# A change to a kernel

A Trainium2 kernel in raw Bass. Each change is traced through the code before it is run; then its result is given, and at the end why.

## The inputs

From the reference program:

~~~python
kernel_name = 'mk_flamingo_gated_d1_seqx_r4_b3d528'
~~~

The reference program's inputs, by name, type and shape:

~~~text
x: float32 [4, 512, 256]
ctx_1024: float32 [4, 512, 256]
g_xattn: float32 [1]
g_ffn: float32 [1]
L0_xattn_W_kv: float32 [256, 512]
L0_xattn_W_q: float32 [256, 256]
L0_xattn_W_proj: float32 [256, 256]
L0_xattn_b_proj: float32 [256]
L0_ffn_gate_w: float32 [8, 256]
L0_ffn_w_up: float32 [8, 768, 256]
L0_ffn_w_down: float32 [8, 256, 384]
L0_ffn_sg_gate: float32 [384, 256]
L0_ffn_sg_up: float32 [384, 256]
L0_ffn_sg_down: float32 [256, 384]
~~~

## The kernel

This version passes the check below. Parts that the changes do not touch are left out, as marked.

~~~python
from contextlib import ExitStack
import concourse.bass as bass
import numpy as np
from concourse import mybir
P = 128
F32, BF16, I32, U32 = mybir.dt.float32, mybir.dt.bfloat16, mybir.dt.int32, mybir.dt.uint32
ALU = mybir.AluOpType
ACT = mybir.ActivationFunctionType
AX = mybir.AxisListType
B, T, D = 4, 512, 256
N = B * T
NT = N // P
TB = T // P
DC = D // P
H, HD = 16, 16
HG = 4
NG = H // HG
UNITS = B * NG
VW = 32
E, HALF, FFN = 8, 384, 768
FC = HALF // P
TOPK = 2
MAX_BLOCKS = (TOPK * N + E * (P - 1)) // P
EPS = 1e-5
K_RUNS = ((0, 1, 2), (0,), (0, 1))
Q_RUNS = ((0, 1), (0, 1, 2), (0,))
PROJECT_AT = (0, 2, 4, 6, 12, 14)
assert 2 * len(PROJECT_AT) == NT - TB
QK_ORDER = [(a, b) for b in range(B) for a in (1, 0)]
OUTS = 2 * (H // 4) + 1
K_PARTS, Q_PARTS = sum(K_RUNS, ()), sum(Q_RUNS, ())
assert sorted(zip(K_PARTS, Q_PARTS)) == [(i, j) for i in range(3) for j in range(3 - i)]
KROWS = len(K_PARTS) * HD
MROWS = 3
LOADS = len(K_RUNS) + len(Q_RUNS) + 1
def build(nc, x, ctxT, g_xattn, g_ffn, w_kv, w_q, w_proj, b_proj, gateT, w_upT, w_downT, out):
    qk_parts = nc.dram_tensor("qk_parts", (2, B, NG, 3, HD * HG, T), BF16, kind="Internal").ap()
    v_rows = nc.dram_tensor("v_rows", (B, P, TB, H * VW), F32, kind="Internal").ap()
    x_slots = nc.dram_tensor("x_slots", (MAX_BLOCKS * P, D), F32, kind="Internal").ap()
    y_slots = nc.dram_tensor("y_slots", (MAX_BLOCKS * P, D), F32, kind="Internal").ap()
    x_dram = x.rearrange("b (t p) d -> p (b t) d", p=P)
    out_dram = out.rearrange("b (t p) d -> p (b t) d", p=P)
    with ExitStack() as ctx:
        def sb(name, shape, dt=F32):
            return ctx.enter_context(nc.sbuf_tensor(name, shape, dt))
        def sem(name):
            return ctx.enter_context(nc.semaphore(name))
        x_sb = sb("x_sb", [P, NT, D])
        rows = sb("rows", [P, NT, D])
        xnT = sb("xnT", [P, DC, N])
        ctx_region = sb("ctx_region", [P, DC * N])
        ctx_sb = ctx_region[:, :].rearrange("p (c n) -> p c n", c=DC)
        probs = ctx_region[:, :].rearrange("p (s n) -> p s n", n=T)
        up_region = sb("up_region", [P, (E + 1) * DC * FFN])
        w_up = up_region[:, :].rearrange("p (e c f) -> p e c f", e=E + 1, c=DC)
        dn_region = sb("dn_region", [P, (E + 1) * FC * D])
        w_dn = dn_region[:, :].rearrange("p (e f n) -> p e f n", e=E + 1, f=FC)
        part_words = B * 2 * 3 * DC * T // 2
        parts = up_region[:, 0:part_words].bitcast(BF16).rearrange("p (b a j c n) -> p b a j c n", b=B, a=2, j=3, c=DC)
        resid = dn_region[:, 0:2 * DC * T].rearrange("p (a c n) -> p a c n", a=2, c=DC)
        v_sb = dn_region[:, 2 * DC * T:2 * DC * T + 2 * TB * H * VW].rearrange(
            "p (s k h w) -> p s k h w", s=2, k=TB, h=H)
        unit_words = 2 * 4 * HG * T // 2 + 4 * TB * HG * VW
        unit_region = sb("unit_region", [P, unit_words])
        k_unit = unit_region[:, 0:4 * HG * T // 2].bitcast(BF16).rearrange("p (s h n) -> p s h n", s=4, h=HG)
        q_unit = unit_region[:, 4 * HG * T // 2:4 * HG * T].bitcast(BF16).rearrange(
            "p (s h n) -> p s h n", s=4, h=HG)
        v_unit = unit_region[:, 4 * HG * T:unit_words].rearrange("p (s k c) -> p s k c", s=4, k=TB)
        attnT = xnT[:, :, N - T:N - T + 2 * P].rearrange("p c (s n) -> p s c n", s=2)
        used = [0]
        def work(words, pattern, **sizes):
            a = used[0]
            used[0] += words
            assert used[0] <= unit_words
            return unit_region[:, a:a + words].rearrange(pattern, **sizes)
        sh_gate = work(FC * T, "p (f n) -> p f n", f=FC)
        sh_hT = work(FC * T, "p (f n) -> p f n", f=FC)
        blk_x = work(2 * D, "p (s d) -> p s d", s=2)
        blk_xT = work(2 * D, "p (s c n) -> p s c n", s=2, c=DC)
        blk_gate = work(HALF, "p f -> p f")
        blk_h = work(HALF, "p f -> p f")
        blk_hT = work(HALF, "p (f n) -> p f n", f=FC)
        blk_y = work(2 * D, "p (s d) -> p s d", s=2)
        logits = work(NT * E, "p (t e) -> p t e", t=NT)
# ... lines 85 to 88 left out
        GB = 3
        got = work(GB * 2 * D, "p (s k d) -> p s k d", s=GB, k=2)
        wq_sb = sb("wq_sb", [P, DC, D])
        wkv_sb = sb("wkv_sb", [P, DC, 2 * D])
        wp_sb = sb("wp_sb", [P, DC, D])
        gate_sb = sb("gate_sb", [P, DC, E])
        bias_sb = sb("bias_sb", [P, D])
        gates = sb("gates", [P, 2])
        tanh_g = sb("tanh_g", [P, 2])
        eps_sb = sb("eps_sb", [P, 1])
        ident = sb("ident", [P, P])
        stats = sb("stats", [P, NT, 6])
        mean_var = sb("mean_var", [P, NT, 2])
# ... lines 102 to 111 left out
        before = sb("before", [P, P], BF16)
# ... lines 113 to 127 left out
        block_e = sb("block_e", [P, MAX_BLOCKS])
        block_ei = sb("block_ei", [P, MAX_BLOCKS], I32)
        slot_f = sb("slot_f", [P, 2, NT])
        slot_i = sb("slot_i", [P, 2, NT], I32)
        pexp = sb("pexp", [P, 2, NT])
        wsel = sb("wsel", [P, 2, NT])
        ps = [ctx.enter_context(nc.psum_tensor(f"ps{i}", [P, 4, 512], F32)) for i in range(2)]
        def bank(i, n=1):
            return ps[i // 4][:, i % 4, :] if n == 1 else ps[i // 4][:, i % 4:i % 4 + n, :]
        x_in = [sem(f"x_in{b}") for b in range(B)]
        ctx_in = [sem(f"ctx_in{b}") for b in range(B)]
        w_attn_in, wq_in = sem("w_attn_in"), sem("wq_in")
        small_in = sem("small_in")
        const_step = sem("const_step")
        ident_done = sem("ident_done")
        tanh_done = sem("tanh_done")
        bias_done = sem("bias_done")
        ones_rows = sem("ones_rows")
        v_ones = sem("v_ones")
# ... lines 147 to 152 left out
        rowsT_ps = sem("rowsT_ps")
        rowsT_sb = sem("rowsT_sb")
        k_ps, v_ps, q_ps = sem("k_ps"), sem("v_ps"), sem("q_ps")
        high_done = sem("high_done")
# ... lines 157 to 177 left out
        atT_ps, atT_sb = sem("atT_ps"), sem("atT_sb")
        proj_ps = sem("proj_ps")
        x1_done = sem("x1_done")
# ... lines 181 to 207 left out
        def _(sp):
            for b in range(B):
                if b == 0:
                    sp.dma_start(wkv_sb[:, :, :], w_kv.rearrange("(c p) n -> p c n", p=P)).then_inc(w_attn_in, 16)
                sp.dma_start(ctx_sb[:, :, b * T:(b + 1) * T],
                             ctxT.rearrange("(c p) n -> p c n", p=P)[:, :, b * T:(b + 1) * T]).then_inc(ctx_in[b], 16)
                sp.dma_start(x_sb[:, b * TB:(b + 1) * TB, :], x_dram[:, b * TB:(b + 1) * TB, :]).then_inc(x_in[b], 16)
                if b == 0:
                    sp.dma_start(wq_sb[:, :, :], w_q.rearrange("(c p) n -> p c n", p=P)).then_inc(wq_in, 16)
            def load_unit(b, g):
                for a, dst, runs in ((1, k_unit, K_RUNS), (0, q_unit, Q_RUNS)):
                    row = 0
                    for run in runs:
                        n = len(run)
                        src = qk_parts[a, bass.ds(b, 1), g, 0:n, :, :].rearrange("a j (d h) n -> (a j d) (h n)", h=HG)
                        to = dst[row:row + n * HD, g, :, :].rearrange("p h n -> p (h n)")
                        sp.dma_start(to, src).then_inc(unit_in[g], 16)
                        row += n * HD
                src = v_rows[bass.ds(b, 1), :, :, g * HG * VW:(g + 1) * HG * VW].rearrange("a p k c -> p (a k) c")
                sp.dma_start(v_unit[:, g, :, :], src).then_inc(unit_in[g], 16)
            for n, (a, b) in enumerate(QK_ORDER):
                sp.wait_ge(low_done, n + 1)
                for g in range(NG):
                    half = P // 2 * (g % 2)
                    sp.dma_start(qk_parts[a, b, g, :, :, :].rearrange("j r n -> r j n"),
                                 parts[half:half + P // 2, b, a, :, g // 2, :]).then_inc(qkv_out[b], 16)
                if a == 1:
                    sp.wait_ge(v_done, b + 1)
# ... lines 236 to 243 left out
            def send_max(u, g):
                sp.wait_ge(nm_split, u + 1)
                for j in range(MROWS):
                    dst = q_unit[KROWS + j:KROWS + j + 1, g, :, :].rearrange("a h (t n) -> a (h t) n", n=P)
                    sp.dma_start(dst, nm_parts[:, j, :]).then_inc(nm_in[g], 16)
# ... lines 249 to 256 left out
            def load_block(j, s):
                sp.dma_start(blk_x[:, s, :], x_slots[bass.ds(j * P, P), :]).then_inc(bx_in[s], 16)
            def store_block(j, s):
                sp.wait_ge(by_sb, j + 1)
                sp.dma_start(y_slots[bass.ds(j * P, P), :], blk_y[:, s, :]).then_inc(by_out[s], 16)
# ... lines 262 to 268 left out
            def sp_block(j, s, load):
                if load:
                    sp.wait_ge(bxT_ps, j + 3)
                    load_block(j + 4, s)
                store_block(j, s)
            sp_block(0, 0, True)
            PAIRS = (MAX_BLOCKS - 5) // 2
# ... lines 276 to 280 left out
            for t in range(NT):
                sp.wait_ge(added, t + 1)
                sp.dma_start(out_dram[:, t, :], x_sb[:, t, :]).then_inc(out_done, 16)
            sp.wait_ge(out_done, 16 * NT)
        @block.gpsimd
        def _(pool):
            nc.gpsimd.memset(ident[:, :], 0.0).then_inc(const_step, 1)
            pool.wait_ge(const_step, 1)
            nc.gpsimd.affine_select(out=ident[:, :], in_=ident[:, :], compare_op=ALU.not_equal, fill=1.0, base=0,
# ... lines 290 to 316 left out
            for t in range(NT):
                pool.wait_ge(rows_done, t // TB + 1)
                nc.gpsimd.tensor_tensor(x_sb[:, t, :], x_sb[:, t, :], bias_sb[:, :], ALU.add).then_inc(resid_base, 1)
            pool.wait_ge(resid_base, NT)
            def split_max(u):
# ... lines 322 to 337 left out
            for t in range(NT):
                for k in range(TOPK):
                    pool.indirect_dma_start(
                        out=x_slots[:, :], out_offset=bass.IndirectOffsetOnAxis(ap=slot_i[:, k, t:t + 1], axis=0),
                        in_=rows[:, t, :], in_offset=None).then_inc(scattered, 16)
            for s in range(2):
                pool.wait_ge(by_out[s], 16 * ((MAX_BLOCKS + 1 - s) // 2))
# ... lines 345 to 353 left out
        def _(act):
            act.dma_start(gates[:, 0:1], g_xattn.partition_broadcast(P)).then_inc(small_in, 16)
            act.dma_start(gates[:, 1:2], g_ffn.partition_broadcast(P)).then_inc(small_in, 16)
            act.dma_start(bias_sb[:, :], b_proj.partition_broadcast(P)).then_inc(small_in, 16)
            act.dma_start(wp_sb[:, :, :], w_proj.rearrange("(c p) n -> p c n", p=P)).then_inc(small_in, 16)
            act.dma_start(gate_sb[:, :, :], gateT.rearrange("(c p) n -> p c n", p=P)).then_inc(small_in, 16)
            act.wait_ge(small_in, 16 * 5)
            nc.scalar.activation(tanh_g[:, :], gates[:, :], ACT.Tanh).then_inc(tanh_done, 1)
            def std_of(b, n):
                act.wait_ge(var_done, n)
                nc.scalar.activation(std[:, b * TB:(b + 1) * TB], mean_var[:, b * TB:(b + 1) * TB, 1], ACT.Sqrt,
                                     bias=eps_sb[:, 0:1]).then_inc(std_done, 1)
            def mid_part(n):
                a, b = QK_ORDER[n]
                act.wait_ge(resid_done, n + 1)
                nc.scalar.copy(parts[:, b, a, 1, :, :], resid[:, a, :, :]).then_inc(mid_done, 1)
            for b in range(B):
                std_of(b, b + 1)
            for b in range(B):
                act.wait_ge(rowsT_ps, b + 1)
                nc.scalar.copy(xnT[:, :, b * T:(b + 1) * T], bank(0, 2)).then_inc(rowsT_sb, 1)
                act.wait_ge(k_ps, b + 1)
                nc.scalar.copy(parts[:, b, 1, 0, :, :], bank(4, 2)).then_inc(high_done, 1)
                if b >= 1:
                    mid_part(2 * b - 1)
# ... lines 379 to 390 left out
            def load_expert(e):
                act.dma_start(w_up[:, bass.ds(e, 1), :, :].rearrange("p a c f -> p (a c) f"),
                              w_upT[bass.ds(e, 1), :, :].rearrange("a (c p) f -> p (a c) f", p=P)).then_inc(w_ffn_in, 16)
                act.dma_start(w_dn[:, bass.ds(e, 1), :, :].rearrange("p a c n -> p (a c) n"),
                              w_downT[bass.ds(e, 1), :, :].rearrange("a (c p) n -> p (a c) n", p=P)
                              ).then_inc(w_ffn_in, 16)
            def copy_max(u):
                if not isinstance(u, int) or u >= 1:
                    act.wait_ge(nm_split, u)
                act.wait_ge(nmT_ps, u + 1)
                nc.scalar.copy(nmT[:, :], bank(7)[0:HG * TB, 0:P]).then_inc(nmT_sb, 1)
            def copy_out(u, s):
                act.wait_ge(pv_done, u * TB + TB)
                nc.scalar.copy(o_sb[:, s, :], bank(6)).then_inc(o_done, 1)
            def exp_slot(u, g, first=False, more_max=True):
                for k in range(TB * HG):
                    kt = k // HG
                    if k % HG == 0 and not (first and kt < 2):
                        act.wait_ge(pv_done, u * TB + kt - 1)
                    act.wait_ge(score_ps, u * TB * HG + k + 1)
                    nc.scalar.activation(probs[:, k % 8, :], bank(4 + k % 2), ACT.Exp).then_inc(exp_done, 1)
                    if k == 3 and not first:
                        copy_out(u - 1, (g + 1) % 2)
                    if k == 4 and more_max:
                        copy_max(u + 1)
            copy_max(0)
# ... lines 417 to 422 left out
                        load_expert(b * 3 + r - 1)
                    exp_slot(b * NG + r, r % NG)
            act.dma_start(x_slots.rearrange("(j p) d -> p j d", p=P),
                          zeros[:, :].unsqueeze(1).to_broadcast([P, MAX_BLOCKS, D])).then_inc(zero_out, 16)
            for u in range(UNITS - 3, UNITS):
                exp_slot(u, u % NG, more_max=u + 1 < UNITS)
            copy_out(UNITS - 1, (UNITS - 1) % 2)
            def copy_rowsT(b):
                act.wait_ge(rowsT_ps, B + b + 1)
                nc.scalar.copy(xnT[:, 0, b * T:(b + 1) * T], bank(2))
                nc.scalar.copy(xnT[:, 1, b * T:(b + 1) * T], bank(5)).then_inc(rowsT_sb, 1)
            for b in range(B):
                std_of(b, B + b + 1)
            for b in range(B):
                copy_rowsT(b)
            act.wait_ge(route, 3)
            nc.scalar.activation(pexp[:, 1, :], pexp[:, 0, :], ACT.Exp).then_inc(pexp_done, 1)
            def shared_silu(i, f):
                act.wait_ge(sh_up_ps, FC * i + f + 1)
                if not isinstance(i, int) or i >= 1:
                    act.wait_ge(sh_hid, FC * i + f - FC + 1)
                nc.scalar.activation(sh_gate[:, f, :], bank(f), ACT.Silu).then_inc(sh_silu, 1)
            for f in range(FC):
                shared_silu(0, f)
            with act.Fori(1, B - 1) as i:
                for f in range(FC):
                    shared_silu(i, f)
            def block_silu(j, first=False):
                act.wait_ge(bup_ps, 2 * j + 1)
                if not first:
                    act.wait_ge(bhid, j)
                nc.scalar.activation(blk_gate[:, :], blk_gu_bank(j, 0), ACT.Silu).then_inc(bsilu, 1)
            def blk_gu_bank(j, which):
                return bank(2 * par[0] + which)[:, 0:HALF]
            def block_hT(j, first=False):
                act.wait_ge(bhT_ps, j + 1)
                if not first:
                    act.wait_ge(by_ps, j)
                nc.scalar.copy(blk_hT[:, :, :], bank(5)[:, 0:HALF].rearrange("p (f n) -> p f n", f=FC)
                               ).then_inc(bhT_sb, 1)
            par = [0]
# ... lines 464 to 479 left out
        def _(dve):
            nc.vector.memset(eps_sb[:, :], EPS)
            dve.sem_inc(attn_rows, 1)
            def ln_stats(b, n):
                for t in range(b * TB, (b + 1) * TB):
                    last = nc.vector.bn_stats(stats[:, t, :], x_sb[:, t, :])
                last.then_inc(stat_done, 1)
                dve.wait_ge(stat_done, n)
                for t in range(b * TB, (b + 1) * TB):
                    last = nc.vector.bn_aggr(mean_var[:, t, :], stats[:, t, :])
                last.then_inc(var_done, 1)
            def ln_apply(b, n):
                dve.wait_ge(std_done, n)
                nc.vector.reciprocal(rstd[:, b * TB:(b + 1) * TB], std[:, b * TB:(b + 1) * TB]).then_inc(rstd_done, 1)
                dve.wait_ge(rstd_done, n)
                for t in range(b * TB, (b + 1) * TB):
                    last = nc.vector.tensor_scalar(rows[:, t, :], x_sb[:, t, :], mean_var[:, t, 0:1],
                                                   rstd[:, t:t + 1], ALU.subtract, ALU.mult)
                last.then_inc(rows_done, 1)
# ... lines 499 to 506 left out
            def low_part(i):
                a, b = QK_ORDER[i]
                dve.wait_ge(mid_done, i + 1)
                nc.vector.tensor_tensor(parts[:, b, a, 2, :, :], resid[:, a, :, :], parts[:, b, a, 1, :, :],
                                        ALU.subtract).then_inc(low_done, 1)
            for n, (a, b) in enumerate(QK_ORDER, 1):
# ... lines 513 to 522 left out
                if n == 2:
                    dve.wait_ge(ident_done, 1)
                    nc.vector.tensor_reduce(same_e[:, :], ident[:, :].rearrange("p (t e) -> p e t", e=E), AX.X,
                                            ALU.add).then_inc(route, 1)
                    dve.wait_ge(route, 1)
                    nc.vector.tensor_copy(same_e_bf[:, :], same_e[:, :])
# ... lines 529 to 531 left out
            def max_pair(w, p, s):
                dve.wait_ge(pair_ps, 8 * w + p + 1)
                nc.vector.tensor_reduce(neg_max[:, s, 2 * p:2 * p + 2], bank(2 * (p % 2), 2), AX.X, ALU.max,
                                        negate=True).then_inc(max_done, 1)
            def normalise(u, b, g):
                dve.wait_ge(oT_ps, u + 1)
                o4 = bank(7).rearrange("p (t h w) -> p t h w", t=TB, h=HG)
                nc.vector.reciprocal(rinv[:, :, :], o4[:, :, :, HD]).then_inc(rinv_done, 1)
                dve.wait_ge(rinv_done, u + 1)
                dst = rows[:, bass.ds(b * TB, TB), g * HG * HD:(g + 1) * HG * HD].rearrange(
                    "p t (h w) -> p t h w", h=HG)
                nc.vector.tensor_tensor(dst, o4[:, :, :, 0:HD],
                                        rinv[:, :, :].unsqueeze(3).to_broadcast([P, TB, HG, HD]), ALU.mult
                                        ).then_inc(attn_rows, 1)
            dve.wait_ge(const_step, 3)
# ... lines 547 to 551 left out
            def dve_slot(u, bu, gu, s, more_max):
                for p in range(8):
                    if more_max:
                        max_pair(u + 2, p, s)
                    if p == 6:
                        normalise(u - 1, bu, gu)
            with dve.Fori(0, B - 1) as b:
                for r in range(1, NG + 1):
                    dve_slot(b * NG + r, b, r - 1, r % 2, True)
            dve_slot(UNITS - 3, B - 1, NG - 4, (UNITS - 3) % 2, True)
            def residual(t):
                if t == 1:
                    dve.wait_ge(resid_base, NT)
                if t >= 1:
                    q = t - 1
                    out_bank = bank(3 if q % 2 else (2 if q < NT - TB else 4))[:, 0:D]
                    dve.wait_ge(proj_ps, q + 1)
                    nc.vector.scalar_tensor_tensor(x_sb[:, q, :], out_bank, tanh_g[:, 0:1], x_sb[:, q, :],
                                                   ALU.mult, ALU.add).then_inc(x1_done, 1)
                if t < NT:
                    dve.wait_ge(atT_ps, t + 1)
                    if t >= 2:
                        dve.wait_ge(proj_ps, t - 1)
                    nc.vector.tensor_copy(attnT[:, t % 2, :, :], bank(t % 2)[:, 0:D].rearrange("p (c n) -> p c n", c=DC)
                                          ).then_inc(atT_sb, 1)
            for i, u in enumerate((UNITS - 2, UNITS - 1)):
                for n, k in enumerate(PROJECT_AT):
                    if k > 11 and PROJECT_AT[n - 1] <= 11:
                        normalise(u - 1, (u - 1) // NG, (u - 1) % NG)
                    residual(i * len(PROJECT_AT) + n)
            def stats2(b):
                dve.wait_ge(x1_done, min((b + 1) * TB, NT))
                ln_stats(b, B + b + 1)
            stats2(0)
            stats2(1)
            normalise(UNITS - 1, B - 1, NG - 1)
            residual(NT - TB)
            stats2(2)
            ln_apply(0, B + 1)
            residual(NT - TB + 1)
            residual(NT - TB + 2)
            ln_apply(1, B + 2)
            residual(NT - TB + 3)
            residual(NT)
            stats2(3)
            ln_apply(2, B + 3)
            ln_apply(3, B + 4)
            def shared_hidden(i, first):
                for f in range(FC):
                    dve.wait_ge(sh_silu, FC * i + f + 1)
                    if not first:
                        dve.wait_ge(sh_y_ps, 2 * i)
                    nc.vector.tensor_tensor(sh_hT[:, f, :], sh_gate[:, f, :], bank(3 + f), ALU.mult
                                            ).then_inc(sh_hid, 1)
            def shared_added(i):
                for q in range(2):
                    dve.wait_ge(sh_y_ps, 2 * i + q + 1)
                    dst = x_sb[:, bass.ds(i * TB + 2 * q, 2), :]
                    nc.vector.scalar_tensor_tensor(dst, bank(6 * q).rearrange("p (t d) -> p t d", t=2),
                                                   tanh_g[:, 1:2], dst, ALU.mult, ALU.add).then_inc(sh_added, 1)
            r = [2]
            def step(ins):
                r[0] += 1
                ins.then_inc(route, 1)
                dve.wait_ge(route, r[0])
# ... lines 617 to 628 left out
            step(nc.vector.tensor_copy(topi[:, :, :], top8_idx[:, :, 0:2].rearrange("p t k -> p k t")))
            for k in range(TOPK):
                last = nc.vector.tensor_tensor(onehot[:, k, :, :], topi[:, k, :].unsqueeze(2).to_broadcast([P, NT, E]),
                                               iota_e[:, :].unsqueeze(1).to_broadcast([P, NT, E]), ALU.is_equal)
            step(last)
            nc.vector.tensor_tensor(chosen[:, :, :], onehot[:, 0, :, :], onehot[:, 1, :, :], ALU.add
                                    ).then_inc(chosen_done, 1)
            dve.wait_ge(totals_ps, 1)
            nc.vector.tensor_copy(totals[:, :], bank(7)[:, 128:129].to_broadcast([P, P])).then_inc(totals_sb, 1)
            shared_hidden(0, True)
            shared_added(0)
            dve.wait_ge(rank_ps, 1)
            nc.vector.tensor_copy(rank[:, :, :], bank(7)[:, 256:256 + NT * E].rearrange("p (t e) -> p t e", e=E))
            step(nc.vector.tensor_copy(count[:, :], bank(7)[:, 384:384 + E]))
            step(nc.vector.tensor_scalar(count_i[:, :], count[:, :], float(P - 1), None, ALU.add))
            step(nc.vector.tensor_scalar(blocks_i[:, :], count_i[:, :], 7, None, ALU.logical_shift_right))
            step(nc.vector.tensor_copy(blocks[:, :], blocks_i[:, :]))
            step(nc.vector.tensor_tensor_scan(ends[:, :], ones_bf[:, 0:E], blocks[:, :], 0.0, ALU.mult, ALU.add))
            step(nc.vector.tensor_tensor(base[:, :], ends[:, :], blocks[:, :], ALU.subtract))
            step(nc.vector.scalar_tensor_tensor(rank[:, :, :], base[:, :].unsqueeze(1).to_broadcast([P, NT, E]),
                                                float(P), rank[:, :, :], ALU.mult, ALU.add))
            step(nc.vector.tensor_tensor(onehot[:, :, :, :], onehot[:, :, :, :],
                                         rank[:, :, :].unsqueeze(1).to_broadcast([P, 2, NT, E]), ALU.mult))
            step(nc.vector.tensor_reduce(slot_f[:, :, :], onehot[:, :, :, :], AX.X, ALU.add))
            nc.vector.tensor_copy(slot_i[:, :, :], slot_f[:, :, :]).then_inc(slots_done, 1)
            step(nc.vector.tensor_tensor(past[:, :, :], ends[:, :].unsqueeze(1).to_broadcast([P, MAX_BLOCKS, E]),
                                         iota_b[:, :].unsqueeze(2).to_broadcast([P, MAX_BLOCKS, E]), ALU.is_le))
            step(nc.vector.tensor_reduce(block_e[:, :], past[:, :, :], AX.X, ALU.add))
            nc.vector.tensor_scalar(block_ei[:, :], block_e[:, :], float(E - 1), None, ALU.min).then_inc(slots_done, 1)
            dve.wait_ge(pexp_done, 1)
            step(nc.vector.tensor_scalar(wsel[:, 1, :], pexp[:, 1, :], 1.0, None, ALU.add))
            step(nc.vector.reciprocal(wsel[:, 0, :], wsel[:, 1, :]))
            step(nc.vector.tensor_scalar(wsel[:, 0, :], wsel[:, 0, :], tanh_g[:, 1:2], None, ALU.mult))
            nc.vector.tensor_tensor(wsel[:, 1, :], wsel[:, 0, :], pexp[:, 1, :], ALU.mult).then_inc(wsel_done, 1)
            with dve.Fori(1, B - 1) as i:
                shared_hidden(i, False)
                shared_added(i)
            def copy_xT(j, s, first=False):
                dve.wait_ge(bxT_ps, j + 1)
                if not first:
                    dve.wait_ge(bup_ps, 2 * j - 2)
                nc.vector.tensor_copy(blk_xT[:, s, :, :], bank(4)[:, 0:D].rearrange("p (c n) -> p c n", c=DC)
                                      ).then_inc(bxT_sb, 1)
            def hidden(j, s, first=False):
                dve.wait_ge(bsilu, j + 1)
                dve.wait_ge(bup_ps, 2 * j + 2)
                if not first:
                    dve.wait_ge(bhT_ps, j)
                nc.vector.tensor_tensor(blk_h[:, :], blk_gate[:, :], bank(2 * s + 1)[:, 0:HALF], ALU.mult
                                        ).then_inc(bhid, 1)
            def copy_y(j, s, first=False):
                dve.wait_ge(by_ps, j + 1)
                if not first:
                    dve.wait_ge(by_out[s], ((j - s) // 2 if isinstance(j, int) else j_half[0]) * 16)
                nc.vector.tensor_copy(blk_y[:, s, :], bank(6 + s)[:, 0:D]).then_inc(by_sb, 1)
            j_half = [None]
# ... lines 685 to 705 left out
            for t in range(NT):
# ... lines 707 to 711 left out
                nc.vector.scalar_tensor_tensor(x_sb[:, t, :], got[:, t % GB, 0, :], wsel[:, 0, t:t + 1], x_sb[:, t, :],
                                               ALU.mult, ALU.add).then_inc(x1_done, 1)
                dve.wait_ge(x1_done, NT + t + 1)
                nc.vector.scalar_tensor_tensor(x_sb[:, t, :], got[:, t % GB, 1, :], wsel[:, 1, t:t + 1], x_sb[:, t, :],
                                               ALU.mult, ALU.add).then_inc(added, 1)
        @block.tensor
        def _(pe):
            def mm(o_, w, m, start=True, stop=True):
                return nc.tensor.matmul(o_, w, m, start=start, stop=stop)
            pe.wait_ge(ident_done, 1)
# ... lines 722 to 739 left out
            def project_q(b):
                pe.wait_ge(rows_done, b + 1)
                if b >= 1:
                    pe.wait_ge(rowsT_sb, b)
                for t in range(TB):
                    for c in range(DC):
                        last = nc.tensor.transpose(bank(c)[:, t * P:(t + 1) * P],
                                                   rows[:, b * TB + t, c * P:(c + 1) * P], ident[:, :])
                last.then_inc(rowsT_ps, 1)
                pe.wait_ge(rowsT_sb, b + 1)
                if b == 0:
                    pe.wait_ge(wq_in, 16)
# ... lines 752 to 761 left out
            def max_tile(w, i, s, waits):
                p = i // 2
                if i % 2 == 0 and waits(p):
                    pe.wait_ge(max_done, 8 * w + p - 1)
                h, qt = i // TB, i % TB
                last = mm(bank(2 * (p % 2) + i % 2), q_unit[0:KROWS, s, h, qt * P:(qt + 1) * P],
                          k_unit[0:KROWS, s, h, :])
                if i % 2 == 1:
                    last.then_inc(pair_ps, 1)
            def turn_max(w, s):
                pe.wait_ge(max_done, 8 * w + 8)
                nc.tensor.transpose(bank(7)[:, 0:P], neg_max[:, s, :], ident[:, :]).then_inc(nmT_ps, 1)
            def pv(u, s, kt, half, first=False):
                if half == 0:
                    pe.wait_ge(exp_done, u * TB * HG + kt * HG + HG)
                    if kt == 0 and not first:
                        pe.wait_ge(o_done, u)
                cols = slice(half * T // 2, (half + 1) * T // 2)
                for h in range(HG):
                    last = nc.tensor.matmul(bank(6)[h * VW:(h + 1) * VW, cols], v_unit[:, s, kt, h * VW:(h + 1) * VW],
                                            probs[:, (kt * HG + h) % 8, cols], start=kt == 0 and half == 0,
                                            stop=kt == TB - 1, skip_group_check=True)
                if half == 1:
                    last.then_inc(pv_done, 1)
            def turn_out(u, s, qt):
                if qt == 0:
                    pe.wait_ge(o_done, u + 1)
                last = nc.tensor.transpose(bank(7)[:, qt * P:(qt + 1) * P], o_sb[:, s, qt * P:(qt + 1) * P], ident[:, :])
                if qt == TB - 1:
                    last.then_inc(oT_ps, 1)
            def slot(u, bu, r, first=False, more_max=True, more_turn=True, also=lambda k: None):
                s, w = r % NG, (r + 2) % NG
                if more_max:
                    pe.wait_ge(unit_in[w], 16 * LOADS * (bu + (r + 2) // NG + 1))
                pe.wait_ge(nm_in[s], 16 * MROWS * (bu + r // NG + 1))
                for k in range(TB * HG):
                    kt, h = k // HG, k % HG
                    if not (first and k < 2):
                        pe.wait_ge(exp_done, u * TB * HG + k - 1)
                    mm(bank(4 + k % 2), k_unit[0:KROWS + MROWS, s, h, kt * P:(kt + 1) * P],
                       q_unit[0:KROWS + MROWS, s, h, :]).then_inc(score_ps, 1)
                    if more_max:
                        max_tile(u + 2, k, w, lambda p: True)
                    if k in (2, 3) and not first:
                        pv(u - 1, (r - 1) % NG, TB - 1, k - 2)
                    if k == TURN_MAX and more_turn:
                        if first:
                            pe.wait_ge(nmT_sb, 1)
                        else:
                            pe.wait_ge(attn_rows, u)
                        turn_max(u + 1, (r + 1) % 2)
                    if k in TURN_OUT and not first:
                        if k == TURN_OUT[0]:
                            if more_turn:
                                pe.wait_ge(nmT_sb, u + 2)
                            else:
                                pe.wait_ge(attn_rows, u)
                        turn_out(u - 1, (r - 1) % 2, k - TURN_OUT[0])
                    if kt >= 1 and k % 2 == 1:
                        pv(u, s, kt - 1, k % HG // 2, first)
                    also(k)
            TURN_MAX, TURN_OUT = 1, (8, 9, 10, 11)
            pe.wait_ge(ones_rows, 1)
            pe.wait_ge(const_step, 3)
            pe.wait_ge(rowsT_sb, B)
            pe.wait_ge(resid_done, 2 * B)
            pe.wait_ge(v_done, B)
            for w in range(2):
                pe.wait_ge(unit_in[w], 16 * LOADS)
                for i in range(16):
                    max_tile(w, i, w, lambda p, w=w: w > 0 or p >= 2)
                if w == 0:
                    turn_max(0, 0)
            slot(0, 0, 0, first=True)
            with pe.Fori(0, B - 1) as b:
                for r in range(1, NG + 1):
                    slot(b * NG + r, b, r)
            def proj_bank(t):
                return bank(3 if t % 2 else (2 if t < NT - TB else 4))[:, 0:D]
            def project_out(t):
                if t >= 1:
                    q = t - 1
                    pe.wait_ge(atT_sb, q + 1)
                    if q >= 2:
                        pe.wait_ge(x1_done, q - 1)
                    for c in range(DC):
                        last = mm(proj_bank(q), attnT[:, q % 2, c, :], wp_sb[:, c, :], c == 0, c == DC - 1)
                    last.then_inc(proj_ps, 1)
                if t < NT:
                    if t >= 2:
                        pe.wait_ge(atT_sb, t - 1)
                    for c in range(DC):
                        last = nc.tensor.transpose(bank(t % 2)[:, c * P:(c + 1) * P], rows[:, t, c * P:(c + 1) * P],
                                                   ident[:, :])
                    last.then_inc(atT_ps, 1)
            slot(UNITS - 3, B - 1, NG - 3)
            pe.wait_ge(small_in, 16 * 5)
            pe.wait_ge(max_done, 8 * UNITS)
            pe.wait_ge(attn_rows, (B - 1) * NG + 1)
            for u in (UNITS - 2, UNITS - 1):
                base_t = (u - UNITS + 2) * len(PROJECT_AT)
                slot(u, B - 1, u % NG, more_max=False, more_turn=u + 1 < UNITS,
                     also=lambda k: project_out(base_t + PROJECT_AT.index(k)) if k in PROJECT_AT else None)
            for half in range(2):
                pv(UNITS - 1, (UNITS - 1) % NG, TB - 1, half)
            pe.wait_ge(attn_rows, UNITS)
            for qt in range(TB):
                turn_out(UNITS - 1, (UNITS - 1) % 2, qt)
            def turn_rows(b):
                pe.wait_ge(rows_done, B + b + 1)
                if b >= 1:
                    pe.wait_ge(rowsT_sb, B + b)
                else:
                    pe.wait_ge(x1_done, NT)
                for t in range(TB):
                    for c in range(DC):
                        last = nc.tensor.transpose(bank(2 + 3 * c)[:, t * P:(t + 1) * P],
                                                   rows[:, b * TB + t, c * P:(c + 1) * P], ident[:, :])
                last.then_inc(rowsT_ps, 1)
            def router(b):
                pe.wait_ge(rowsT_sb, B + b + 1)
                for t in range(b * TB, (b + 1) * TB):
                    for c in range(DC):
                        last = mm(bank(7)[:, t * E:(t + 1) * E], xnT[:, c, t * P:(t + 1) * P], gate_sb[:, c, :],
                                  c == 0, c == DC - 1)
                last.then_inc(logit_ps, 1)
            def shared_up(i, f, first):
                if not first:
                    pe.wait_ge(sh_hid, FC * i + f - FC + 1)
                    if f == 0:
                        pe.wait_ge(sh_added, 2 * i - 1)
                for half in range(2):
                    for c in range(DC):
                        col = half * HALF + f * P
                        last = mm(bank(3 * half + f), w_up[:, E, c, col:col + P], xnT[:, c, bass.ds(i * T, T)],
                                  c == 0, c == DC - 1)
                last.then_inc(sh_up_ps, 1)
            def shared_down(i, first):
                pe.wait_ge(sh_hid, FC * i + FC)
                for q in range(2):
                    if not first and q == 1:
                        pe.wait_ge(sh_added, 2 * i)
                    for t in range(2):
                        for f in range(FC):
                            tok = (2 * q + t) * P
                            last = mm(bank(6 * q)[:, t * D:(t + 1) * D], sh_hT[:, f, tok:tok + P], w_dn[:, E, f, :],
                                      f == 0, f == FC - 1)
                    last.then_inc(sh_y_ps, 1)
            pe.wait_ge(attn_rows, UNITS + 1)
            for t in range(NT - TB, NT + 1):
                project_out(t)
            turn_rows(0)
            router(0)
            turn_rows(1)
            router(1)
            turn_rows(2)
            router(2)
            pe.wait_ge(w_ffn_in, 16 * 2 * (E + 1))
            shared_up(0, 0, True)
            turn_rows(3)
            router(3)
            pe.wait_ge(rowsT_sb, 2 * B)
            shared_up(0, 1, True)
            shared_up(0, 2, True)
            pe.wait_ge(chosen_done, 3)
            mm(bank(7)[:, 128:129], chosen[:, :, :].rearrange("p t e -> p (t e)"), ones_bf[:, 0:1]).then_inc(totals_ps, 1)
            shared_down(0, True)
            pe.wait_ge(totals_sb, 1)
            pe.wait_ge(const_step, 8)
            mm(bank(7)[:, 256:256 + NT * E], before[:, :], chosen[:, :, :].rearrange("p t e -> p (t e)"), True, False)
            mm(bank(7)[:, 256:256 + NT * E], totals[:, :], before_tile[:, :, :].rearrange("p t e -> p (t e)"),
               False, True)
            mm(bank(7)[:, 384:384 + E], totals[:, :], same_e_bf[:, :]).then_inc(rank_ps, 1)
            with pe.Fori(1, B - 1) as i:
                for f in range(FC):
                    shared_up(i, f, False)
                shared_down(i, False)
            def expert(j):
                return pe.value_load(block_ei[0:1, bass.ds(j, 1)], min_val=0, max_val=E - 1)
            def turn_x(j, s, half, first=False):
                pe.wait_ge(bx_in[s], 16 * (half + 1))
                if not first:
                    pe.wait_ge(bxT_sb, j)
                for c in range(DC):
                    last = nc.tensor.transpose(bank(4)[:, c * P:(c + 1) * P], blk_x[:, s, c * P:(c + 1) * P],
                                               ident[:, :])
                last.then_inc(bxT_ps, 1)
            def up(j, s, first=False):
                e = expert(j)
                pe.wait_ge(bxT_sb, j + 1)
                if not first:
                    pe.wait_ge(bhid, j - 1)
                for g in range(2):
                    for c in range(DC):
                        last = mm(bank(2 * s + g)[:, 0:HALF], blk_xT[:, s, c, :],
                                  w_up[:, bass.ds(e, 1), c, g * HALF:(g + 1) * HALF].rearrange("p a f -> p (a f)"),
                                  c == 0, c == DC - 1)
                    last.then_inc(bup_ps, 1)
            def turn_h(j, first=False):
                pe.wait_ge(bhid, j + 1)
                if not first:
                    pe.wait_ge(bhT_sb, j)
                for f in range(FC):
                    last = nc.tensor.transpose(bank(5)[:, f * P:(f + 1) * P], blk_h[:, f * P:(f + 1) * P], ident[:, :])
                last.then_inc(bhT_ps, 1)
            def down(j, s, first=False):
                e = expert(j)
                pe.wait_ge(bhT_sb, j + 1)
                if not first:
                    pe.wait_ge(by_sb, j - 1)
                for f in range(FC):
                    last = mm(bank(6 + s)[:, 0:D], blk_hT[:, f, :],
                              w_dn[:, bass.ds(e, 1), f, :].rearrange("p a n -> p (a n)"), f == 0, f == FC - 1)
                last.then_inc(by_ps, 1)
# ... lines 976 to 1005 left out
def kernel(x, ctx_1024, g_xattn, g_ffn, L0_xattn_W_kv, L0_xattn_W_q, L0_xattn_W_proj, L0_xattn_b_proj,
# ... lines 1007 to 1009 left out
    def arr(a):
        return np.asarray(a)
    def by_unit(w):
        return w.reshape(D, NG, HG, HD).transpose(0, 1, 3, 2).reshape(D, D)
    shared_up = np.concatenate([arr(L0_ffn_sg_gate), arr(L0_ffn_sg_up)], axis=0)[None]
# ... lines 1015 to 1029 left out
    args = [nc.dram_tensor(f"in_{k}", v.shape, mybir.dt.from_np(v.dtype), kind="ExternalInput").ap()
            for k, v in host.items()]
    out = nc.dram_tensor("out", (B, T, D), F32, kind="ExternalOutput").ap()
# ... lines 1033 to 1036 left out
~~~

## The check

Each version is built for the chip and then run in the instruction-level simulator with its race detector on. The run must end, and the outputs must be finite and agree with the reference within bounds. A version can fail by a data race, a semaphore race, a deadlock, NaN or inf, wrong values, a read of memory that it has not written, or a refusal by the build. The simulator fills memory that was never written with NaN and refuses most reads of bytes that still belong to an earlier tile.

## Change 1, to the kernel above

~~~diff
--- before.py
+++ after.py
@@ -66,7 +66,7 @@
         q_unit = unit_region[:, 4 * HG * T // 2:4 * HG * T].bitcast(BF16).rearrange(
             "p (s h n) -> p s h n", s=4, h=HG)
         v_unit = unit_region[:, 4 * HG * T:unit_words].rearrange("p (s k c) -> p s k c", s=4, k=TB)
-        attnT = xnT[:, :, N - T:N - T + 2 * P].rearrange("p c (s n) -> p s c n", s=2)
+        attnT = xnT[:, :, N - T:N].rearrange("p c (s n) -> p s c n", s=TB)
         used = [0]
         def work(words, pattern, **sizes):
             a = used[0]
@@ -134,6 +134,16 @@
         ps = [ctx.enter_context(nc.psum_tensor(f"ps{i}", [P, 4, 512], F32)) for i in range(2)]
         def bank(i, n=1):
             return ps[i // 4][:, i % 4, :] if n == 1 else ps[i // 4][:, i % 4:i % 4 + n, :]
+        def turned(t):
+            half = 0 if t < NT - TB else (t - NT + TB) // 2
+            return bank(t % 2)[:, half * D:(half + 1) * D]
+        def projected(t):
+            if t < NT - TB:
+                return bank(2 + t % 2)[:, 0:D]
+            half = (t - NT + TB) // 2
+            return bank(4 - t % 2)[:, half * D:(half + 1) * D]
+        def rowsT_bank(b, c):
+            return bank((2, 1)[b % 2] + (3, 5)[b % 2] * c)
         x_in = [sem(f"x_in{b}") for b in range(B)]
         ctx_in = [sem(f"ctx_in{b}") for b in range(B)]
         w_attn_in, wq_in = sem("w_attn_in"), sem("wq_in")
@@ -429,12 +439,20 @@
             copy_out(UNITS - 1, (UNITS - 1) % 2)
             def copy_rowsT(b):
                 act.wait_ge(rowsT_ps, B + b + 1)
-                nc.scalar.copy(xnT[:, 0, b * T:(b + 1) * T], bank(2))
-                nc.scalar.copy(xnT[:, 1, b * T:(b + 1) * T], bank(5)).then_inc(rowsT_sb, 1)
-            for b in range(B):
-                std_of(b, B + b + 1)
-            for b in range(B):
-                copy_rowsT(b)
+                for c in range(DC):
+                    last = nc.scalar.copy(xnT[:, c, b * T:(b + 1) * T], rowsT_bank(b, c))
+                last.then_inc(rowsT_sb, 1)
+            std_of(0, B + 1)
+            std_of(1, B + 2)
+            for t in range(NT - TB, NT):
+                act.wait_ge(atT_ps, t + 1)
+                nc.scalar.copy(attnT[:, t % TB, :, :], turned(t).rearrange("p (c n) -> p c n", c=DC)).then_inc(atT_sb, 1)
+            std_of(2, B + 3)
+            copy_rowsT(0)
+            copy_rowsT(1)
+            std_of(3, B + 4)
+            copy_rowsT(2)
+            copy_rowsT(3)
             act.wait_ge(route, 3)
             nc.scalar.activation(pexp[:, 1, :], pexp[:, 0, :], ACT.Exp).then_inc(pexp_done, 1)
             def shared_silu(i, f):
@@ -563,41 +581,38 @@
                 if t == 1:
                     dve.wait_ge(resid_base, NT)
                 if t >= 1:
-                    q = t - 1
-                    out_bank = bank(3 if q % 2 else (2 if q < NT - TB else 4))[:, 0:D]
-                    dve.wait_ge(proj_ps, q + 1)
-                    nc.vector.scalar_tensor_tensor(x_sb[:, q, :], out_bank, tanh_g[:, 0:1], x_sb[:, q, :],
-                                                   ALU.mult, ALU.add).then_inc(x1_done, 1)
-                if t < NT:
+                    dve.wait_ge(proj_ps, t)
+                    nc.vector.scalar_tensor_tensor(x_sb[:, t - 1, :], projected(t - 1), tanh_g[:, 0:1],
+                                                   x_sb[:, t - 1, :], ALU.mult, ALU.add).then_inc(x1_done, 1)
+                if t < NT - TB:
                     dve.wait_ge(atT_ps, t + 1)
-                    if t >= 2:
-                        dve.wait_ge(proj_ps, t - 1)
-                    nc.vector.tensor_copy(attnT[:, t % 2, :, :], bank(t % 2)[:, 0:D].rearrange("p (c n) -> p c n", c=DC)
+                    if t >= TB:
+                        dve.wait_ge(proj_ps, t - TB + 1)
+                    nc.vector.tensor_copy(attnT[:, t % TB, :, :], turned(t).rearrange("p (c n) -> p c n", c=DC)
                                           ).then_inc(atT_sb, 1)
+            def stats2(b):
+                dve.wait_ge(x1_done, (b + 1) * TB)
+                ln_stats(b, B + b + 1)
             for i, u in enumerate((UNITS - 2, UNITS - 1)):
                 for n, k in enumerate(PROJECT_AT):
                     if k > 11 and PROJECT_AT[n - 1] <= 11:
                         normalise(u - 1, (u - 1) // NG, (u - 1) % NG)
-                    residual(i * len(PROJECT_AT) + n)
-            def stats2(b):
-                dve.wait_ge(x1_done, min((b + 1) * TB, NT))
-                ln_stats(b, B + b + 1)
-            stats2(0)
-            stats2(1)
+                    t = i * len(PROJECT_AT) + n
+                    residual(t)
+                    if t > TB and t % TB == 1:
+                        stats2(t // TB - 1)
             normalise(UNITS - 1, B - 1, NG - 1)
             residual(NT - TB)
             stats2(2)
             ln_apply(0, B + 1)
-            residual(NT - TB + 1)
-            residual(NT - TB + 2)
             ln_apply(1, B + 2)
-            residual(NT - TB + 3)
-            residual(NT)
+            for t in range(NT - TB + 1, NT + 1):
+                residual(t)
             stats2(3)
             ln_apply(2, B + 3)
             ln_apply(3, B + 4)
-            def shared_hidden(i, first):
-                for f in range(FC):
+            def shared_hidden(i, first, chunks=range(FC)):
+                for f in chunks:
                     dve.wait_ge(sh_silu, FC * i + f + 1)
                     if not first:
                         dve.wait_ge(sh_y_ps, 2 * i)
@@ -635,8 +650,7 @@
                                     ).then_inc(chosen_done, 1)
             dve.wait_ge(totals_ps, 1)
             nc.vector.tensor_copy(totals[:, :], bank(7)[:, 128:129].to_broadcast([P, P])).then_inc(totals_sb, 1)
-            shared_hidden(0, True)
-            shared_added(0)
+            shared_hidden(0, True, range(1))
             dve.wait_ge(rank_ps, 1)
             nc.vector.tensor_copy(rank[:, :, :], bank(7)[:, 256:256 + NT * E].rearrange("p (t e) -> p t e", e=E))
             step(nc.vector.tensor_copy(count[:, :], bank(7)[:, 384:384 + E]))
@@ -655,6 +669,7 @@
                                          iota_b[:, :].unsqueeze(2).to_broadcast([P, MAX_BLOCKS, E]), ALU.is_le))
             step(nc.vector.tensor_reduce(block_e[:, :], past[:, :, :], AX.X, ALU.add))
             nc.vector.tensor_scalar(block_ei[:, :], block_e[:, :], float(E - 1), None, ALU.min).then_inc(slots_done, 1)
+            shared_hidden(0, True, range(1, FC))
             dve.wait_ge(pexp_done, 1)
             step(nc.vector.tensor_scalar(wsel[:, 1, :], pexp[:, 1, :], 1.0, None, ALU.add))
             step(nc.vector.reciprocal(wsel[:, 0, :], wsel[:, 1, :]))
@@ -836,24 +851,23 @@
             with pe.Fori(0, B - 1) as b:
                 for r in range(1, NG + 1):
                     slot(b * NG + r, b, r)
-            def proj_bank(t):
-                return bank(3 if t % 2 else (2 if t < NT - TB else 4))[:, 0:D]
+            def turn_attn(t):
+                for c in range(DC):
+                    last = nc.tensor.transpose(turned(t)[:, c * P:(c + 1) * P], rows[:, t, c * P:(c + 1) * P],
+                                               ident[:, :])
+                last.then_inc(atT_ps, 1)
+            def project(t):
+                pe.wait_ge(atT_sb, t + 1)
+                for c in range(DC):
+                    last = mm(projected(t), attnT[:, t % TB, c, :], wp_sb[:, c, :], c == 0, c == DC - 1)
+                last.then_inc(proj_ps, 1)
             def project_out(t):
                 if t >= 1:
-                    q = t - 1
-                    pe.wait_ge(atT_sb, q + 1)
-                    if q >= 2:
-                        pe.wait_ge(x1_done, q - 1)
-                    for c in range(DC):
-                        last = mm(proj_bank(q), attnT[:, q % 2, c, :], wp_sb[:, c, :], c == 0, c == DC - 1)
-                    last.then_inc(proj_ps, 1)
-                if t < NT:
-                    if t >= 2:
-                        pe.wait_ge(atT_sb, t - 1)
-                    for c in range(DC):
-                        last = nc.tensor.transpose(bank(t % 2)[:, c * P:(c + 1) * P], rows[:, t, c * P:(c + 1) * P],
-                                                   ident[:, :])
-                    last.then_inc(atT_ps, 1)
+                    if t >= 3:
+                        pe.wait_ge(x1_done, t - 2)
+                    project(t - 1)
+                if t < NT - TB:
+                    turn_attn(t)
             slot(UNITS - 3, B - 1, NG - 3)
             pe.wait_ge(small_in, 16 * 5)
             pe.wait_ge(max_done, 8 * UNITS)
@@ -867,15 +881,14 @@
             pe.wait_ge(attn_rows, UNITS)
             for qt in range(TB):
                 turn_out(UNITS - 1, (UNITS - 1) % 2, qt)
+            project_out(NT - TB)
             def turn_rows(b):
                 pe.wait_ge(rows_done, B + b + 1)
-                if b >= 1:
-                    pe.wait_ge(rowsT_sb, B + b)
-                else:
-                    pe.wait_ge(x1_done, NT)
+                if b >= 2:
+                    pe.wait_ge(rowsT_sb, B + b - 1)
                 for t in range(TB):
                     for c in range(DC):
-                        last = nc.tensor.transpose(bank(2 + 3 * c)[:, t * P:(t + 1) * P],
+                        last = nc.tensor.transpose(rowsT_bank(b, c)[:, t * P:(t + 1) * P],
                                                    rows[:, b * TB + t, c * P:(c + 1) * P], ident[:, :])
                 last.then_inc(rowsT_ps, 1)
             def router(b):
@@ -908,30 +921,34 @@
                                       f == 0, f == FC - 1)
                     last.then_inc(sh_y_ps, 1)
             pe.wait_ge(attn_rows, UNITS + 1)
-            for t in range(NT - TB, NT + 1):
-                project_out(t)
-            turn_rows(0)
-            router(0)
-            turn_rows(1)
-            router(1)
-            turn_rows(2)
-            router(2)
+            for t in range(NT - TB, NT):
+                turn_attn(t)
+            for t in range(NT - TB, NT):
+                if t == NT - TB + 1:
+                    pe.wait_ge(x1_done, NT - TB)
+                project(t)
+            for b in range(2):
+                turn_rows(b)
+            for b in range(2):
+                router(b)
+            for b in range(2, B):
+                turn_rows(b)
+            for b in range(2, B):
+                router(b)
             pe.wait_ge(w_ffn_in, 16 * 2 * (E + 1))
+            pe.wait_ge(x1_done, NT)
             shared_up(0, 0, True)
-            turn_rows(3)
-            router(3)
-            pe.wait_ge(rowsT_sb, 2 * B)
-            shared_up(0, 1, True)
-            shared_up(0, 2, True)
             pe.wait_ge(chosen_done, 3)
             mm(bank(7)[:, 128:129], chosen[:, :, :].rearrange("p t e -> p (t e)"), ones_bf[:, 0:1]).then_inc(totals_ps, 1)
-            shared_down(0, True)
+            shared_up(0, 1, True)
             pe.wait_ge(totals_sb, 1)
             pe.wait_ge(const_step, 8)
             mm(bank(7)[:, 256:256 + NT * E], before[:, :], chosen[:, :, :].rearrange("p t e -> p (t e)"), True, False)
             mm(bank(7)[:, 256:256 + NT * E], totals[:, :], before_tile[:, :, :].rearrange("p t e -> p (t e)"),
                False, True)
             mm(bank(7)[:, 384:384 + E], totals[:, :], same_e_bf[:, :]).then_inc(rank_ps, 1)
+            shared_up(0, 2, True)
+            shared_down(0, True)
             with pe.Fori(1, B - 1) as i:
                 for f in range(FC):
                     shared_up(i, f, False)
~~~

### Trace

1. Hunks in order.
- `attnT` grows from two 128-column slots of `xnT` to four (`xnT[:, :, N - T:N]`).
- New helpers `turned`, `projected` and `rowsT_bank` use banks 0/1, 2/3/4 and 2,5 or 1,6.
- ACT: `copy_rowsT` uses `rowsT_bank`; the `std_of` calls are spread out; ACT makes the `attnT` copies for t = 12..15.
- DVE: `residual` copies only for t < 12; `stats2` moves into the unit loop; the tail residuals are reordered; `shared_hidden` takes `chunks`; `shared_hidden(0, True)` is split and `shared_added(0)` goes.
- PE: `turn_attn` and `project` replace the old body; the waits in `turn_rows` change; the `turn_rows`/`router` order, `shared_up(0, 1..2)` and `shared_down(0, True)` move.

2. `attnT` bytes. `xnT` columns 1536..2047 split into four slots of 128, so the shape fits. DVE writes slot t%4 after `dve.wait_ge(proj_ps, t - TB + 1)`. At t = 4 that is proj_ps >= 1, so project(0) has read slot 0. At t = 11 it is >= 8, so project(7) is done with slot 3. ACT writes slots 0..3 at t = 12..15 after `act.wait_ge(atT_ps, t + 1)`. PE issues those transposes after project(11), and the Trainium skill's TensorE page states that matmuls complete in program order. The earlier readers are finished.

3. Banks for t < 12. `turned(t)` is bank t%2, columns 0:256. Before turn_attn(2), `project(1)` waits `atT_sb >= 2`, so copies 0 and 1 are out. `projected(t - 1)` at t = 3 is bank 2, last read for tile 0, and `pe.wait_ge(x1_done, t - 2)` asks for 1. At t = 11 it writes bank 2 for tile 10; x1_done >= 9 covers tile 8. Ordered.

4. Moved `project_out(NT - TB)`. At t = 12 it waits x1_done >= 10, and DVE reached 11 in `residual(11)`. It also needs atT_sb >= 12, again from `residual(11)`. It writes bank 3 and raises proj_ps to 12. DVE then runs `normalise(UNITS - 1, ...)`, fed by the turn_out calls ahead on PE, and `residual(12)` waits proj_ps >= 12. No cycle here.

5. Tail transposes. Is turn_attn(14) ordered with ACT's copy of tile 12? PE runs `for t in range(NT - TB, NT): turn_attn(t)` with no wait inside. Tile 12 is bank 0 columns 0:256 and tile 14 is bank 0 columns 256:512. ACT may read the first half once atT_ps reaches 13 while PE writes the second. The bytes are disjoint, but the bank and quadrants are shared. The Trainium skill's PSUM page states that two engines on one bank × quadrant at once collide even at disjoint columns. So this is a hardware hazard, possible on some schedules; whether the race detector counts disjoint columns is not shown. The same shape recurs for project(14) in bank 4 against `residual(13)`, and project(15) in bank 3 against `residual(14)`.

6. Same columns in that tail. project(13) writes bank 3 columns 0:256, last holding tile 11. `if t == NT - TB + 1: pe.wait_ge(x1_done, NT - TB)` asks for 12, which is tile 11 added. project(12) uses bank 4, last read by an exp covered by the final pv waits. No overlap of bytes remains.

7. `atT_sb` now has two producers. DVE raises it to 12; PE waits for 12 in project(11) before issuing the transposes that release ACT. The increments are therefore ordered, and no wait can be met by the wrong one.

8. LayerNorm tail. `t > TB and t % TB == 1` fires at t = 5 and t = 9, giving stats2(0) with x1_done = 5 against 4, and stats2(1) with 9 against 8. var_done runs 5, 6, 7, 8. ACT's `std_of(2, B + 3)` needs 7, made by stats2(2) before ln_apply(0). `std_of(3, B + 4)` sits behind copy_rowsT(0) and (1), which need rows_done 5 and 6 only; DVE gives those from std_done 5 and 6. No cycle. ln_apply(0) overwrites rows 0..3 and ln_apply(1) rows 4..7, which PE transposed long before, as the atT_ps waits show. ln_apply(3) follows `residual(16)`, hence proj_ps = 16.

9. `turn_rows`. b = 0 uses banks 2 and 5, b = 1 banks 1 and 6, b = 2 waits rowsT_sb >= 5, b = 3 waits >= 6. Bank 2 last held tile 10, covered by x1_done >= 12. Bank 1 last held tiles 13 and 15, read by ACT and covered by atT_sb >= 16. Bank 6 was copied under o_done before turn_out. copy_rowsT(3) overwrites the attnT bytes after rowsT_ps, which follows every project. shared_up(0, 0) writes banks 0 and 3 after x1_done >= NT. Closed.

10. Shared expert, tile group 0. sh_up_ps goes 1 and 2 around the totals matmul. DVE does f = 0 (sh_hid = 1), waits rank_ps, computes the slots, then f = 1, 2 (sh_hid = 3). PE's shared_down(0) waits sh_hid >= 3, writes banks 0 and 6, and sets sh_y_ps = 2. shared_up(0, 2) does not wait on DVE, so this part advances.

11. Who consumes that sh_y_ps? Before, `shared_added(0)` added banks 0 and 6 into `x_sb` tiles 0..3 and raised `sh_added` to 2. The diff removes that call. The added DVE lines are `shared_hidden(0, True, range(1))` and `shared_hidden(0, True, range(1, FC))`; neither increments sh_added. The line offsets of the following hunk (836 to 851) match the shown additions, so no hidden hunk restores it.

12. Loop trips. `pe.Fori(0, B - 1)` must cover b = 0, 1, 2 to lead into slot 13, and the shared loop starts at i = 1. First trip, i = 1, on PE: `pe.wait_ge(sh_hid, FC * i + f - FC + 1)` asks for 1, held at 3. Then `pe.wait_ge(sh_added, 2 * i - 1)` asks for 1, held at 0.

13. Can sh_added rise? DVE enters its own Fori with `shared_hidden(1, False)`, which first waits `sh_silu >= 4`. ACT's `shared_silu(1, 0)` waits `sh_up_ps >= 4`, and PE has given 3. DVE's `shared_added(1)` comes after that wait. The chain is PE on sh_added, DVE on sh_silu, ACT on sh_up_ps, back to PE. The printed increments of sh_added are all inside shared_added; the left-out lines are unchanged, and the old count of two per group, matching waits `2 * i - 1` and `2 * i`, leaves no other source.

14. Weighing. The stall at i = 1 holds on every schedule. The shared-bank overlap of step 5 comes earlier in time but concerns disjoint columns and depends on timing and on the detector's granularity, so it ranks second. Missing group 0 contributions would give wrong values, but the run is not expected to get that far. The forecast is a hang at `shared_up(1, 0, False)`.

Verdict before the run: it deadlocks (chance of passing: 2 in 100).

### Result

The version failed with a data race.

~~~text
PsumBankConflict: PSUM bank conflict (core 0): Activation READ(ps0) and the earlier PE WRITE(ps0) both use PSUM bank 0, partitions 0-31, and nothing orders them: the earlier instruction is PE instruction #1254 and engine Activation is only synchronized with PE instructions through #1250.
Prior Instruction I-3760 :  PE Matmult out=[dt.float32@ps0_set+384:[[2048, 128], [1, 128]]] in=[dt.float32@ident_set:[[128, 128], [1, 128]], dt.float32@rows_set+3712:[[4096, 128], [1, 128]]] start_tensor_calc=True stop_tensor_calc=True is_transpose=True tile_size=(128, 128) tile_position=(0, 0)  update:S[atT_ps]++1
Current Instruction I-1501 : ACT TensorCopy wait:S[atT_ps]>=13 out=[dt.float32@xnT_set+1536:[[4096, 128], [2048, 2], [1, 128]]] in=[dt.float32@ps0_set:[[2048, 128], [1, 256]]]  update:S[atT_sb]++1
~~~

## Trying a fix

Step 5 found this. PE #1254 (I-3760), `rows_set+3712`, is tile 14's second transpose; Activation's I-1501 reads tile 12 from bank 0, ordered only through #1250. Step 5's twins in banks 1, 4 and 3 need waits too, and steps 11 to 13 name the missing `shared_added(0)`.

~~~diff
--- before.py
+++ after.py
@@ -671,4 +671,5 @@
             nc.vector.tensor_scalar(block_ei[:, :], block_e[:, :], float(E - 1), None, ALU.min).then_inc(slots_done, 1)
             shared_hidden(0, True, range(1, FC))
+            shared_added(0)
             dve.wait_ge(pexp_done, 1)
             step(nc.vector.tensor_scalar(wsel[:, 1, :], pexp[:, 1, :], 1.0, None, ALU.add))
@@ -923,8 +924,10 @@
             pe.wait_ge(attn_rows, UNITS + 1)
             for t in range(NT - TB, NT):
+                if t >= NT - TB + 2:
+                    pe.wait_ge(atT_sb, t - 1)
                 turn_attn(t)
             for t in range(NT - TB, NT):
-                if t == NT - TB + 1:
-                    pe.wait_ge(x1_done, NT - TB)
+                if t > NT - TB:
+                    pe.wait_ge(x1_done, t - 1)
                 project(t)
             for b in range(2):
~~~

Tiles 14 and 15 now wait for `atT_sb` 13 and 14, so the copies of tiles 12 and 13 have left banks 0 and 1. Projections 13, 14 and 15 wait for `x1_done` 12, 13 and 14, which earlier projections feed, so no cycle appears. `shared_added(0)` restores `sh_added` to 2 and follows the slots, while `shared_down(0, True)` needs only `sh_hid` 3. The remaining risk is a left-out reader of bank 7 or of the reordered rows. Chance of passing: 87 in 100.

The patched version passed the check.

The run confirms the patched version as a whole (it was not run on a chip); no hunk was tested alone. The new waits order each read of a bank before the next write, and none exceeds what the shared banks require, so the fault is cured. Given up: tiles 14 and 15 turning during the copies of 12 and 13, and projections 14 and 15 running before `residual(13)` and `residual(14)`. "Step 5's twins in banks 1, 4 and 3": step 5 names only banks 4 and 3; tile 15 against tile 13 in bank 1 follows by `t % 2`.

## Why change 1 failed

The rule that decides is the Trainium skill's PSUM page: two engines must be kept apart by bank × 32-partition quadrant, whatever the columns. Before the change, `pe.wait_ge(atT_sb, t - 1)` stood before each tail transpose and `pe.wait_ge(x1_done, q - 1)` before each tail projection. For tiles 12 to 15 the change dropped the first and kept the second only for tile 13.

The second fault has a plain rule: a wait for at least a count needs somebody to raise the count. `shared_added(0)` had supplied the two increments of `sh_added` that the loop's first trip on PE asks for.

A chip is exposed to the first fault too: if the accesses overlap in time, that page reports `PSUM_COLLISION`, status 1004, and wrong data for the reader.

The trace in hindsight. Step 5 found the exact pair, then called it "possible on some schedules" and left open whether the detector counts disjoint columns. Step 14 ranked it below the stall. The stated check fails a version by "a data race", and step 5 had shown that no wait orders these two in one bank and its quadrants. Being unordered is a property of the waits, not of timing, and the pair comes long before `shared_up(1, 0, False)`. Those waits and the page's rule were at hand before the run. That the detector counts disjoint columns was not printed then, so step 5 was right to leave it open; the message settles it. What misled is the ranking in step 14 and the verdict of a deadlock.

The stall of steps 11 to 13 stands by the printed lines, provided that no left-out line raises `sh_added`: it stays 0 while PE needs 1. It was never run by itself, since the race stopped the first version and the patched version calls `shared_added(0)` before the DVE loop. The bank 4 and bank 3 overlaps that step 5 named for project(14) and project(15) were real by the same rule and were not reported. In the patched version `pe.wait_ge(x1_done, t - 1)` orders both.

To carry over. When a change packs two tiles into column halves of one PSUM bank in the same quadrants, check that waits order any two engines' accesses to it, such as a read of one half against PE's write of the other; disjoint columns give no protection. An unordered pair met early outranks a certain deadlock met later.
